# A change to a kernel

A Trainium2 kernel in Tile. Each change is traced through the code before it is run; then its result is given, and at the end why.

## The inputs

From the reference program:

~~~python
kernel_name = 'mk_prb_d1_jaxref_r4_55c6e7'
~~~

The reference program's inputs, by name, type and shape:

~~~text
L0_attn_hidden_states: float32 [4, 2048, 256]
L0_attn_Wq: float32 [256, 256]
L0_attn_Wk: float32 [256, 256]
L0_attn_Wv: float32 [256, 256]
L0_attn_conv_q: float32 [256, 4]
L0_attn_conv_k: float32 [256, 4]
L0_attn_conv_v: float32 [256, 4]
L0_attn_W_init: float32 [1, 16, 16, 16]
L0_attn_ln_gamma: float32 [16]
L0_attn_ln_beta: float32 [16]
L0_attn_Wg: float32 [256, 256]
L0_attn_Wo: float32 [256, 256]
L0_ffn_Wr: float32 [256, 16]
L0_ffn_br: float32 [16]
L0_ffn_W1: float32 [16, 256, 256]
L0_ffn_b1: float32 [16, 256]
L0_ffn_g1: float32 [16, 256]
L0_ffn_be1: float32 [16, 256]
L0_ffn_W2: float32 [16, 256, 256]
L0_ffn_b2: float32 [16, 256]
~~~

## The kernel

This version passes the check below. Parts that the changes do not touch are left out, as marked.

~~~python
from contextlib import ExitStack
import concourse.bass as bass
import concourse.tile as tile
from concourse import mybir
from concourse.masks import make_identity
from concourse._compat import with_exitstack
FP = mybir.dt.float32
I32 = mybir.dt.int32
AF = mybir.ActivationFunctionType
ALU = mybir.AluOpType
AX = mybir.AxisListType
PSUM = bass.MemoryType.PSUM
DRAM = bass.MemoryType.DRAM
PE = mybir.EngineType.PE
DVE = mybir.EngineType.DVE
P = 128
LN_EPS = 1e-5
L2_EPS = 1e-12
@with_exitstack
def titans_moe_kernel(
    ctx: ExitStack,
    tc: tile.TileContext,
    x, Wq, Wk, Wv, conv_q, conv_k, conv_v, W_init, ln_gamma, ln_beta, Wg, Wo,
    Wr, br, W1, b1, g1, be1, W2, b2,
    out,
):
    nc = tc.nc
    B, L, D = x.shape
    N = B * L
    H = W_init.shape[1]
    DK = W_init.shape[2]
    E = Wr.shape[1]
    KS = conv_q.shape[1]
    HALO = KS - 1
    BLK = 512
    NB = N // BLK
    BPB = L // BLK
    NC = BLK // P
    NTT = N // P
    HH = H // 2
    NS = (2 * N + E * (P - 1)) // P
    xf = x.rearrange("b l d -> (b l) d")
    of = out.rearrange("b l d -> (b l) d")
    SPLIT = 10
    NT = 4
    const = ctx.enter_context(tc.tile_pool(name="const", bufs=1))
    keep = ctx.enter_context(tc.tile_pool(name="keep", bufs=1))
    dram = ctx.enter_context(tc.tile_pool(name="dram", bufs=1, space=DRAM))
    pmm = ctx.enter_context(tc.tile_pool(name="pmm", bufs=6, space=PSUM))
    po = ctx.enter_context(tc.tile_pool(name="po", bufs=1, space=PSUM))
    pst = ctx.enter_context(tc.tile_pool(name="pst", bufs=1, space=PSUM))
    def bank():
        return pmm.tile([P, BLK], FP, name="mm")
    xn_d = dram.tile([N, D], FP, name="xn_d")
    slot_d = [dram.tile([P * NS, 1], I32, name=f"slot_d{j}") for j in range(NT)]
    ys_d = dram.tile([P * NS, D], FP, name="ys_d")
    res_d = dram.tile([SPLIT * BLK, D], FP, name="res_d")
    XB = 2 * BLK
    LATE = (NB - SPLIT) * XB
    SCR = NB * XB
    WSZ = E * 2 * D
    BIG = LATE + 2 * WSZ + E * D
    big = keep.tile([P, BIG], FP, name="big")
    SCRN = BIG - SCR
    scr = big[:, SCR:]
    TAIL = SCRN - 4 * BLK
    osq, sqq = (
# ... lines 68 to 71 left out
    )
    def at(off, n):
        return big[:, off : off + n]
    def block_at(i):
        return (i - SPLIT) * XB if i >= SPLIT else LATE + i * XB
    xnT = [at(block_at(i), XB).rearrange("p (a t) -> p a t", a=2) for i in range(NB)]
    w1 = at(LATE, WSZ).rearrange("p (e k) -> p e k", e=E)
    b1b = at(LATE + WSZ, E * D).rearrange("p (e k) -> p e k", e=E)
    w2 = at(LATE + WSZ + E * D, WSZ).rearrange("p (e k) -> p e k", e=E)
    def load_w(w, src, j, n, eng):
        es = slice(j * n, (j + 1) * n)
        eng.dma_start(
            out=w[:, es, :].rearrange("p e (a o) -> p e a o", a=2),
            in_=src[es].rearrange("e (a p) o -> p e a o", p=P),
        )
    def load_b1(j):
        es = bass.ts(j, E // 2)
        nc.sync.dma_start(
            out=b1b[:, es, :].rearrange("p e o -> p (e o)"),
            in_=b1[es].rearrange("e o -> (e o)").partition_broadcast(P),
        )
    ident = const.tile([P, P], FP, name="ident")
    make_identity(nc, ident)
    nhalf = const.tile([P, NC], FP, name="nhalf")
    nc.gpsimd.memset(nhalf, -0.5)
    tok = const.tile([P, NTT], I32, name="tok")
    nc.gpsimd.iota(tok, pattern=[[P, NTT]], base=0, channel_multiplier=1)
    addr_i = const.tile([P, 2, NTT], I32, name="addr_i")
    pos_i = const.tile([P, 2, NTT], I32, name="pos_i")
    wts = const.tile([P, 2, NTT], FP, name="wts")
    et_i = const.tile([1, NS], I32, name="et_i")
    g1T = const.tile([P, E, 4], FP, name="g1T")
    slots = const.tile([P, NS], I32, name="slots")
    wr = const.tile([P, 2, E], FP, name="wr")
    brT = const.tile([E, 1], FP, name="brT")
    wT = {}
    def load_weight(n, w, eng):
        j = len(wT)
        wl = at(block_at(NB - 1 - j // 2) + j % 2 * 2 * D, 2 * D).rearrange(
            "p (o i) -> p o i", o=2
        )
        wT[n] = const.tile([P, 2, D], FP, name=f"w{n}T")
        eng.dma_start(out=wl, in_=w.rearrange("(o p) i -> p o i", p=P))
        return wl
    def turn_weight(n, wl):
        pw = bank()
        for a in range(2):
            for o in range(2):
                nc.tensor.transpose(
                    pw[:, a * D + o * P : a * D + (o + 1) * P],
                    wl[:, o, bass.ts(a, P)], ident,
                )
        nc.scalar.copy(wT[n].rearrange("p a o -> p (a o)"), pw)
    cw = {n: const.tile([P, 2, KS], FP, name=f"c{n}") for n in "kqv"}
    bd = const.tile([P, P], FP, name="bd")
    nc.gpsimd.memset(bd, 1.0)
    bd3 = bd.rearrange("p (h d) -> p h d", d=DK)
    nc.gpsimd.affine_select(
        out=bd3, in_=bd3, pattern=[[-DK, HH], [0, DK]], compare_op=ALU.is_ge,
        fill=0.0, base=0, channel_multiplier=1,
    )
    nc.gpsimd.affine_select(
# ... lines 134 to 136 left out
    cz = const.tile([P, P], FP, name="cz")
# ... lines 138 to 142 left out
    ex = const.tile([P, NC, 2, P], FP, name="ex")
# ... lines 144 to 150 left out
    tiny = const.tile([P, 1], FP, name="tiny")
    nc.gpsimd.memset(tiny, LN_EPS * L2_EPS)
    tiny2 = const.tile([P, 1], FP, name="tiny2")
    nc.gpsimd.memset(tiny2, L2_EPS)
    s0c = const.tile([P, 2, DK], FP, name="s0c")
    s0 = const.tile([P, 2, P], FP, name="s0")
    gb = const.tile([P, 2], FP, name="gb")
    def load_small():
        for n, w in (("k", conv_k), ("v", conv_v), ("q", conv_q)):
            nc.scalar.dma_start(out=cw[n], in_=w.rearrange("(a p) j -> p a j", p=P))
        nc.scalar.dma_start(
            out=s0c, in_=W_init[0].rearrange("(o h) k v -> (h k) o v", o=2)
        )
        for j, w in enumerate((ln_gamma, ln_beta)):
            for h in range(HH):
                nc.sync.dma_start(
                    out=gb[bass.ts(h, DK), j : j + 1],
                    in_=w.rearrange("(d o) -> d o", o=1),
                )
    hm = const.tile([P, HH], FP, name="hm")
    par = const.tile([P, 2], FP, name="par")
    cen = const.tile([P, P], FP, name="cen")
    hv = const.tile([P, 2, 2, 32], FP, name="hv")
    nc.gpsimd.memset(hv, 0.0)
    NVZ = 2
    vzs = [const.tile([P, 2 * H * 32], FP, name=f"vz{r}") for r in range(NVZ)]
    for t in vzs:
        nc.gpsimd.memset(t, 0.0)
    halo = {n: const.tile([P, 2, HALO], FP, name=f"halo_{n}") for n in "kqv"}
    czb = cz.unsqueeze(1).to_broadcast([P, 4, P])
    bdb = bd.unsqueeze(1).to_broadcast([P, 2, P])
    def more_constants():
        for n in "kqv":
            nc.vector.tensor_scalar(
                cw[n][:, :, KS - 1], cw[n][:, :, KS - 1], 1.0, None, ALU.add
            )
        nc.vector.tensor_copy(hm, bd3[:, :, 0])
        nc.vector.tensor_reduce(par, hm.rearrange("p (r j) -> p j r", j=2), AX.X, ALU.add)
        nc.vector.scalar_tensor_tensor(cen, bd, -1.0 / DK, ident, ALU.mult, ALU.add)
        for o in range(2):
            for z, f in enumerate((1.0 / DK, LN_EPS)):
                nc.vector.tensor_scalar(
                    hv[:, z, o, bass.ts(o, HH)], hm, f, None, ALU.mult
                )
        s0m = const.tile([P, 2], FP, name="s0m")
        nc.vector.tensor_reduce(s0m, s0c, AX.X, ALU.add)
        nc.vector.scalar_tensor_tensor(
            s0c, s0m.unsqueeze(2).to_broadcast([P, 2, DK]), -1.0 / DK, s0c,
            ALU.mult, ALU.add,
        )
        for o in range(2):
            nc.vector.tensor_tensor(
                s0[:, o, :].rearrange("p (h d) -> p h d", d=DK), bd3,
                s0c[:, o, :].unsqueeze(1).to_broadcast([P, HH, DK]), ALU.mult,
            )
    TE = NTT * E
    logit = scr[:, 0:TE].rearrange("p (t e) -> p t e", e=E)
    XT = NC * D
    assert TE + 4 * XT + 2 * BLK <= SCRN
    def ln_load(i):
        o_ = TE + (i % 2) * 2 * XT
        xt = scr[:, o_ : o_ + XT].rearrange("p (c d) -> p c d", c=NC)
        nc.sync.dma_start(
            out=xt, in_=xf[bass.ts(i, BLK), :].rearrange("(c p) d -> p c d", p=P)
        )
    def ln(i, sp):
        rows = bass.ts(i, BLK)
        o_ = TE + (i % 2) * 2 * XT
        xt = scr[:, o_ : o_ + XT].rearrange("p (c d) -> p c d", c=NC)
        xn = scr[:, o_ + XT : o_ + 2 * XT].rearrange("p (c d) -> p c d", c=NC)
        o_ = TE + 4 * XT + (i % 2) * BLK
        lgT = scr[0:E, o_ : o_ + BLK]
        st = sp.tile([P, NC, 6], FP, name="st")
        mv = sp.tile([P, NC, 2], FP, name="mv")
        for c in range(NC):
            nc.vector.bn_stats(st[:, c, :], xt[:, c, :])
            nc.vector.bn_aggr(mv[:, c, :], st[:, c, :])
        ve = sp.tile([P, NC], FP, name="ve")
        nc.vector.tensor_scalar(ve, mv[:, :, 1], LN_EPS, None, ALU.add)
        rs = sp.tile([P, NC], FP, name="rs")
        nc.gpsimd.tensor_tensor(rs, ve, nhalf, ALU.pow)
        mr = sp.tile([P, NC], FP, name="mr")
        nc.vector.scalar_tensor_tensor(mr, mv[:, :, 0], -1.0, rs, ALU.mult, ALU.mult)
        for c in range(NC):
            nc.scalar.activation(
                xn[:, c, :], xt[:, c, :], AF.Identity,
                bias=mr[:, c : c + 1], scale=rs[:, c : c + 1],
            )
        nc.scalar.dma_start(
            out=xn_d[rows, :].rearrange("(c p) d -> p c d", p=P), in_=xn
        )
        if i + 2 < NB:
            ln_load(i + 2)
        for a in range(2):
            pt = bank()
            for c in range(NC):
                nc.tensor.transpose(
                    pt[:, bass.ts(c, P)], xn[:, c, bass.ts(a, P)], ident
                )
            nc.scalar.copy(xnT[i][:, a, :], pt)
        pl = bank()
        for a in range(2):
            nc.tensor.matmul(
                pl[0:E, :], wr[:, a, :], xnT[i][:, a, :], start=(a == 0), stop=(a == 1)
            )
        nc.scalar.activation(lgT, pl[0:E, :], AF.Identity, bias=brT)
        pt = bank()
        for c in range(NC):
            nc.tensor.transpose(
                pt[:, bass.ts(c, E)], lgT[:, bass.ts(c, P)], ident[:E, :E]
            )
        nc.vector.tensor_copy(
            logit[:, bass.ts(i, NC), :],
            pt[:, 0 : NC * E].rearrange("p (c e) -> p c e", e=E),
        )
    def routing(qp):
        room = {"at": TE, "end": 7 * TE}
        def take(n):
            o_ = room["at"]
            room["at"] += n
            assert room["at"] <= room["end"]
            return scr[:, o_ : o_ + n]
        def big_():
            return take(TE).rearrange("p (t e) -> p t e", e=E)
# ... lines 275 to 277 left out
        def small():
            return take(NTT)
        def over_e(t):
            return t.unsqueeze(2).to_broadcast([P, NTT, E])
# ... lines 282 to 303 left out
        )
        def first_max(src, k):
            m = small()
            nc.vector.tensor_reduce(m, src, AX.X, ALU.max)
# ... lines 308 to 333 left out
        yield
        def scan(src, n, mk):
            cur, s, r = src, 1, 0
            while s < n:
                nxt = mk(r)
                nc.vector.tensor_copy(nxt[:, 0:s], cur[:, 0:s])
                nc.vector.tensor_tensor(
                    nxt[:, s:n], cur[:, s:n], cur[:, 0 : n - s], ALU.add
                )
                yield
                cur, s, r = nxt, 2 * s, r + 1
            return cur
# ... lines 346 to 351 left out
        for j in range(2):
            pt = bank()
            nc.tensor.matmul(pt, tri, msk[:, bass.ts(j, hb), :], start=True, stop=True)
            nc.vector.tensor_tensor(
                pos[:, bass.ts(j, hb), :], pos[:, bass.ts(j, hb), :],
                pt.rearrange("p (t e) -> p t e", e=E), ALU.add,
            )
        yield
        cmpt = tot.rearrange("p t e -> p (t e)").rearrange("p (e t) -> p e t", e=E)
        nc.vector.tensor_tensor(
            cmpt, cnt.unsqueeze(2).to_broadcast([P, E, NTT]),
            io64.unsqueeze(1).to_broadcast([P, E, NTT]), ALU.is_gt,
        )
        yield
        nt = take(E)
        nc.vector.tensor_reduce(nt, cmpt, AX.X, ALU.add)
        yield
        tend = yield from scan(nt, E, lambda r: take(E))
        base = take(E)
        nc.vector.tensor_tensor(base, tend, nt, ALU.subtract)
        nc.vector.tensor_scalar(base, base, float(P), None, ALU.mult)
        nc.vector.tensor_tensor(
            pos, pos, base.unsqueeze(1).to_broadcast([P, NTT, E]), ALU.add
        )
        yield
        posf = take(2 * NTT).rearrange("p (k t) -> p k t", k=2)
        for k in range(2):
            nc.vector.tensor_tensor(t, pos, oh[k], ALU.mult)
            yield
            nc.vector.tensor_reduce(posf[:, k, :], t, AX.X, ALU.add)
            yield
        nc.vector.tensor_copy(pos_i, posf)
        lo = qp.tile([P, 2, NTT], I32, name="lo")
        nc.vector.tensor_scalar(lo, pos_i, P - 1, None, ALU.bitwise_and)
        hi = qp.tile([P, 2, NTT], I32, name="hi")
        nc.vector.tensor_scalar(hi, pos_i, 7, None, ALU.logical_shift_right)
        nc.vector.scalar_tensor_tensor(addr_i, lo, float(NS), hi, ALU.mult, ALU.add)
        yield
        room["at"], room["end"] = 2 * TE, 5 * TE
        nc.vector.tensor_tensor(t, logit, over_e(m1), ALU.subtract)
        nc.scalar.activation(t, t, AF.Exp)
# ... lines 393 to 396 left out
        sm = small()
        nc.vector.tensor_reduce(sm, t, AX.X, ALU.add)
        yield
        p1 = small()
        nc.vector.reciprocal(p1, sm)
        p2 = small()
        nc.vector.tensor_tensor(p2, e2, p1, ALU.mult)
        den = small()
        nc.vector.tensor_tensor(den, p1, p2, ALU.add)
        nc.vector.tensor_scalar(den, den, 1e-9, None, ALU.max)
        rden = small()
        nc.vector.reciprocal(rden, den)
        nc.vector.tensor_tensor(wts[:, 0, :], p1, rden, ALU.mult)
        nc.vector.tensor_tensor(wts[:, 1, :], p2, rden, ALU.mult)
        yield
        le = take(NS * E)[0:1, :].rearrange("p (s e) -> p s e", e=E)
        nc.vector.tensor_tensor(
            le, ios.unsqueeze(2).to_broadcast([1, NS, E]),
            tend[0:1, :].unsqueeze(1).to_broadcast([1, NS, E]), ALU.is_ge,
        )
        yield
        et = take(NS)[0:1, :]
        nc.vector.tensor_reduce(et, le, AX.X, ALU.add)
        nc.vector.tensor_scalar(et_i, et, float(E - 1), None, ALU.min)
        yield
    def scatter():
        for g in range(NTT):
            for k in range(2):
                tc.keep_in_program_order(nc.gpsimd.indirect_dma_start(
                    out=slot_d[(2 * g + k) % NT][:, :],
                    out_offset=bass.IndirectOffsetOnAxis(
                        ap=addr_i[:, k, g : g + 1], axis=0
                    ),
                    in_=tok[:, g : g + 1],
                    in_offset=None,
                ))
                yield
    def slot_tables(bp):
        for j in range(NT):
            sl = slots if j == 0 else bp.tile([P, NS], I32, name="sl", tag="acc")
            nc.sync.dma_start(
                out=sl, in_=slot_d[j].rearrange("(p s) o -> p (s o)", p=P)
            )
            if j > 0:
                nc.vector.tensor_tensor(slots, slots, sl, ALU.add)
    A = {}
    G = {}
    state = {}
    def over_d(t, n):
        return t.unsqueeze(2).to_broadcast([P, n, DK])
    def values(t):
        return t.rearrange("p (a s d) -> p a s d", s=4, d=DK)[:, :, 0:4:3, :]
    def project(i, n, bp):
        a_ = A.setdefault(i, {})
        zT = bp.tile([P, 2, BLK], FP, name=f"{n}T", bufs=1 if n == "v" else 2)
        a_[n] = zT
        for o in range(2):
            pp = bank()
            for a in range(2):
                nc.tensor.matmul(
                    pp, wT[n][:, a, bass.ts(o, P)], xnT[i][:, a, :],
                    start=(a == 0), stop=(a == 1),
                )
            raw = bp.tile([P, HALO + BLK], FP, name="raw")
            if i % BPB == 0:
                nc.gpsimd.memset(raw[:, 0:HALO], 0.0)
            else:
                nc.gpsimd.tensor_copy(raw[:, 0:HALO], halo[n][:, o, :])
            nc.scalar.copy(raw[:, HALO:], pp)
            acc = bp.tile([P, BLK], FP, name="acc")
            nc.scalar.activation(
                acc, pp, AF.Copy, scale=cw[n][:, o, KS - 1 : KS]
            )
            for j in range(KS - 1):
                nc.vector.scalar_tensor_tensor(
                    acc, raw[:, j : j + BLK], cw[n][:, o, j : j + 1], acc,
                    ALU.mult, ALU.add,
                )
            if i % BPB < BPB - 1:
                nc.gpsimd.tensor_copy(halo[n][:, o, :], raw[:, BLK : BLK + HALO])
            nc.scalar.activation(zT[:, o, :], acc, AF.Silu)
    def keys(i, bp):
        a_ = A[i]
        kt = bp.tile([P, NC, D], FP, name="kt")
        ss = bp.tile([P, NC, H], FP, name="ss", bufs=1)
        for u in range(2):
            pt = bank()
            for c in range(2):
                for o in range(2):
                    nc.tensor.transpose(
                        pt[:, c * D + o * P : c * D + (o + 1) * P],
                        a_["k"][:, o, bass.ts(2 * u + c, P)], ident,
                    )
            nc.scalar.copy(kt[:, 2 * u : 2 * u + 2, :].rearrange("p c d -> p (c d)"), pt)
            sq = bp.tile([P, BLK], FP, name="sqk", bufs=1)
            nc.scalar.activation(sq, pt, AF.Square)
            nc.vector.tensor_reduce(
                ss[:, 2 * u : 2 * u + 2, :].rearrange("p c h -> p (c h)"),
                sq.rearrange("p (h d) -> p h d", d=DK), AX.X, ALU.add,
            )
        a_["kt"], a_["ss"] = kt, ss
    def keys_root(i, bp):
        ss = A[i]["ss"]
        nc.scalar.activation(ss, ss, AF.Sqrt, bias=tiny2)
    def keys_rest(i, bp):
        rn = bp.tile([P, NC, H], FP, name="rn")
        nc.vector.reciprocal(rn, A[i]["ss"])
        A[i]["rn"] = rn
    def vals(i, u):
# ... lines 506 to 517 left out
        nc.vector.tensor_tensor(
            values(vz),
            pt.rearrange("p (a s d) -> p a s d", s=2, d=DK),
            over_d(rn, 2 * H).rearrange("p (a s) d -> p a s d", s=2),
            ALU.mult,
        )
        for c in range(2):
            a_["vz"].append(vz[:, c * H * 32 : (c + 1) * H * 32])
    def mask_q(g, cp):
        i, c = divmod(g, NC)
        qm = cp.tile([P, 2, 2, P], FP, name="qm")
        nc.gpsimd.tensor_tensor(
            qm, A[i]["q"][:, :, bass.ts(c, P)].unsqueeze(2).to_broadcast([P, 2, 2, P]),
            par.unsqueeze(1).unsqueeze(3).to_broadcast([P, 2, 2, P]), ALU.mult,
        )
        A[i].setdefault("qm", {})[c] = qm
    def scores(g, cp):
        i, c = divmod(g, NC)
        a_, cols = A[i], bass.ts(c, P)
        qm = a_["qm"].pop(c)
        ps = [bank() for r in range(4)]
        for o in range(2):
            for r in range(4):
                rows = bass.ts(r, 32)
                nc.tensor.matmul(
                    ps[r][:, bass.ts(o, 2 * P)], a_["k"][rows, o, cols], qm[rows, o, :, :],
                    start=True, stop=True,
                )
        sm = []
        for r in range(4):
            s = cp.tile([P, 2, 2, P], FP, name="sm", bufs=8)
            nc.vector.tensor_tensor(
                s.rearrange("p o j q -> p (o j) q"),
                ps[r].rearrange("p (z q) -> p z q", q=P), czb, ALU.mult,
            )
            sm.append(s)
        G[g] = sm
    def mix(g, bp, cp):
        i, c = divmod(g, NC)
        a_, cols, sm = A[i], bass.ts(c, P), G.pop(g)
        in_seq = g % (BPB * NC)
        vz = a_["vz"][c]
        if in_seq == 0:
            state["p"] = pst.tile([P, 2, P], FP, name="st")
            state["s"] = s0
        pu = state["p"]
        if c % 2 == 0:
            a_["pso"] = po.tile([P, 2, 2, P], FP, name="pso")
        pso = a_["pso"]
        for o in range(2):
            nc.tensor.matmul(
                pso[:, o, c % 2, :], state["s"][:, o, :], a_["q"][:, o, cols],
                start=(c % 2 == 0 and o == 0), stop=False, skip_group_check=True,
            )
        for o in range(2):
            for j in range(2):
                for r in range(4):
                    h = o * HH + 2 * r + j
                    nc.tensor.matmul(
                        pso[bass.ts(r, 32), o, c % 2, :], vz[:, bass.ts(h, 32)],
                        sm[r][:, o, j, :],
                        start=False, stop=(j == 1), skip_group_check=True,
                    )
        if in_seq == 0:
            for o in range(2):
                nc.tensor.matmul(
                    pu[:, o, :], ident, s0[:, o, :],
                    start=(o == 0), stop=False, skip_group_check=True,
                )
        if in_seq < BPB * NC - 1:
            for o in range(2):
                nc.tensor.matmul(
                    pu[:, o, :], a_["kt"][:, c, bass.ts(o, P)],
                    values(vz)[:, bass.ts(o, 4)],
                    start=False, stop=True, skip_group_check=True,
                )
            s2 = cp.tile([P, 2, P], FP, name="s")
            nc.vector.tensor_tensor(s2, pu, bdb, ALU.mult)
            state["s"] = s2
        if c == 0:
            a_["oc"] = bp.tile([P, 2, BLK], FP, name="oc", bufs=1)
        if c % 2 == 1:
            to = slice((c - 1) * P, (c + 1) * P)
            src = pso.rearrange("p o c q -> p o (c q)")
            nc.scalar.copy(a_["oc"][:, :, to], src)
            nc.scalar.activation(osq[:, :, to], src, AF.Square)
    def sums(i, cs):
        a_ = A[i]
        to = slice(cs[0] * P, (cs[-1] + 1) * P)
        for o in range(2):
            nc.scalar.activation(sqq[:, o, to], a_["q"][:, o, to], AF.Square)
        pv = bank()
        for z, t in enumerate((osq, sqq)):
            for o in range(2):
                for c in cs:
                    nc.tensor.matmul(
                        pv[bass.ts(c, 32), 0:P], hv[:, z, o, :], t[:, o, bass.ts(c, P)],
                        start=(z == 0 and o == 0), stop=(z == 1 and o == 1),
                        skip_group_check=True,
                    )
        a_["pv"] = pv
    def sums_root(i, cs, bp):
        a_ = A[i]
        rows = slice(cs[0] * 32, (cs[-1] + 1) * 32)
        if "sd" not in a_:
            a_["sd"] = bp.tile([P, P], FP, name="sd", bufs=1)
        nc.scalar.activation(
            a_["sd"][rows, :], a_["pv"][rows, 0:P], AF.Sqrt, bias=tiny[rows, :]
        )
    def norm_out(i, cs):
        a_ = A[i]
        rows = slice(cs[0] * 32, (cs[-1] + 1) * 32)
        to = slice(cs[0] * P, (cs[-1] + 1) * P)
        n = len(cs) * P
        rs = a_["sd"]
        nc.vector.reciprocal(rs[rows, :], rs[rows, :])
        oc = a_["oc"]
        for o in range(2):
            pb = bank()
            for z, c in enumerate(cs):
                nc.tensor.matmul(
                    pb[:, bass.ts(z, P)], ex[rows, c, o, :], rs[rows, :],
                    start=True, stop=True,
                )
            nc.vector.tensor_tensor(oc[:, o, to], oc[:, o, to], pb[:, 0:n], ALU.mult)
            nc.scalar.activation(
                oc[:, o, to], oc[:, o, to], AF.Identity, bias=gb[:, 1:2], scale=gb[:, 0:1]
            )
            pg = bank()
            for a in range(2):
# ... lines 648 to 650 left out
                )
            nc.vector.tensor_tensor(oc[:, o, to], oc[:, o, to], pg[:, 0:n], ALU.mult)
    def rows2(t, u):
        return t[bass.ts(u, 2 * P), :].rearrange("(c p) d -> p c d", p=P)
    def y_at(u):
        j = u % 2 + (2 if u >= SPLIT * NC // 2 else 0)
        return at(SCR + j * 4 * D, 4 * D).rearrange("p (z d) -> p z d", z=4)
    def gather(u):
        for z in range(4):
            c, k = divmod(z, 2)
            tc.keep_in_program_order(nc.gpsimd.indirect_dma_start(
                out=y_at(u)[:, z, :],
                out_offset=None,
                in_=ys_d[:, :],
                in_offset=bass.IndirectOffsetOnAxis(
                    ap=pos_i[:, k, 2 * u + c : 2 * u + c + 1], axis=0
                ),
            ))
    def experts_out(u, r):
        for z in range(4):
            c, k = divmod(z, 2)
            g = 2 * u + c
            nc.vector.scalar_tensor_tensor(
                r[:, c, :], y_at(u)[:, z, :], wts[:, k, g : g + 1], r[:, c, :],
                ALU.mult, ALU.add,
            )
        nc.sync.dma_start(out=rows2(of, u), in_=r)
    def project_out(u, cp):
        i, c = divmod(2 * u, NC)
        a_ = A[i]
        xr = cp.tile([P, 2, D], FP, name="xr")
        nc.sync.dma_start(out=xr, in_=rows2(xf, u))
        py = bank()
        for c_ in range(2):
            for o in range(2):
                nc.tensor.matmul(
                    py[:, bass.ts(c_, D)], a_["oc"][:, o, bass.ts(c + c_, P)],
                    wT["o"][:, o, :], start=(o == 0), stop=(o == 1),
                )
        nc.vector.tensor_tensor(xr, py.rearrange("p (c d) -> p c d", c=2), xr, ALU.add)
        if i < SPLIT:
            nc.sync.dma_start(out=rows2(res_d, u), in_=xr)
        else:
            gather(u)
            experts_out(u, xr)
        if c == NC - 2:
            del A[i]
    def finish_early(cp):
        for u in range(SPLIT * NC // 2):
            gather(u)
            r = cp.tile([P, 2, D], FP, name="xr")
            nc.sync.dma_start(out=r, in_=rows2(res_d, u))
            yield
            experts_out(u, r)
    def attention(first, last, bp, cp, beside):
        every = list(range(NC))
        project(first, "k", bp)
# ... lines 708 to 715 left out
        beside(-2)
        mask_q(first * NC, cp)
        project(first + 1, "k", bp)
        beside(-1)
        n = (last - first) * NC
        for st in range(n + 1):
            g = first * NC + st
            i, c = divmod(g, NC)
            more, more2 = i + 1 < last, i + 2 < last
            if c < NC - 1 and st < n:
                mask_q(g + 1, cp)
            if st < n:
                scores(g, cp)
            if st >= 1:
                mix(g - 1, bp, cp)
            if c == 0:
                if st < n:
# ... lines 733 to 744 left out
                if done:
                    norm_out(i - 1, cs)
                    for u in range(cs[0] // 2, NC // 2):
                        project_out((i - 1) * NC // 2 + u, cp)
                if more:
                    project(i + 1, "v", bp)
            elif c == 1:
                if more:
                    project(i + 1, "q", bp)
            elif c == 2:
                if more:
                    vals(i + 1, 0)
            else:
                if more:
                    mask_q(g + 1, cp)
                else:
                    sums(i, every[:2])
                    sums_root(i, every[:2], bp)
                    norm_out(i, every[:2])
                    project_out(i * NC // 2, cp)
                if more2:
                    project(i + 2, "k", bp)
            beside(st)
    with ExitStack() as ph:
        bp = ph.enter_context(tc.tile_pool(name="bp", bufs=2))
        cp = ph.enter_context(tc.tile_pool(name="cp", bufs=2))
        sp = ph.enter_context(tc.tile_pool(name="sp", bufs=2))
        qp = ph.enter_context(tc.tile_pool(name="qp", bufs=1))
        todo = {"ln": 2, "route": None, "scatter": None, "w": 0}
        ln_load(0)
        nc.scalar.dma_start(out=wr, in_=Wr.rearrange("(a p) e -> p a e", p=P))
        nc.scalar.dma_start(out=brT, in_=br.rearrange("(e o) -> e o", o=1))
# ... lines 777 to 780 left out
        wq, wg, wo = (
            load_weight(n, w, nc.sync) for n, w in (("q", Wq), ("g", Wg), ("o", Wo))
        )
        ln(0, sp)
        turn_weight("k", wk)
        more_constants()
        ln(1, sp)
        turn_weight("v", wv)
        zero_i = bp.tile([P, NS], I32, name="zero_i", tag="raw")
        nc.gpsimd.memset(zero_i, 0)
        for j in range(NT):
            nc.sync.dma_start(
                out=slot_d[j].rearrange("(p s) o -> p (s o)", p=P), in_=zero_i
            )
        for n, w in (("q", wq), ("g", wg), ("o", wo)):
            turn_weight(n, w)
        def beside(st):
            if st >= NC and st % NC == 0:
                i = st // NC - 1
                if i % 2 == 1 and i < 2 * 4:
                    load_w(w1, W1, i // 2, E // 4, nc.sync)
            if todo["ln"] < NB:
                for _ in range(2):
                    ln(todo["ln"], sp)
                    todo["ln"] += 1
                return
            if todo["route"] is None:
                todo["route"] = routing(qp)
            if todo["scatter"] is None:
                for _ in range(4):
                    if next(todo["route"], "end") == "end":
                        todo["scatter"] = scatter()
                        for j in range(3):
                            load_w(w2, W2, j, E // 4, nc.sync)
                        load_b1(1)
                        break
                return
            for _ in range(8):
                if next(todo["scatter"], "end") == "end":
                    if todo["w"] == 0:
                        slot_tables(bp)
                        todo["w"] = 1
                    break
        attention(0, SPLIT, bp, cp, beside)
        assert todo["w"] == 1
    with ExitStack() as ph:
        wp = ph.enter_context(tc.tile_pool(name="wp", bufs=1, reuse_waits="tile"))
        mp = ph.enter_context(tc.tile_pool(name="mp", bufs=3, reuse_waits="tile"))
        load_b1(0)
        load_w(w2, W2, 3, E // 4, nc.sync)
        b2b = wp.tile([P, E, D], FP, name="b2b")
        nc.scalar.dma_start(
            out=b2b.rearrange("p e o -> p (e o)"),
            in_=b2.rearrange("e o -> (e o)").partition_broadcast(P),
        )
        gl = wp.tile([E, 2, D], FP, name="gl")
        nc.sync.dma_start(out=gl[:, 0, :], in_=g1)
        nc.sync.dma_start(out=gl[:, 1, :], in_=be1)
        pg = bank()
        for j in range(2):
# ... lines 841 to 847 left out
        )
        M = {}
        def fetch(t):
            xg = mp.tile([P, D], FP, name="xg", bufs=4)
            nc.gpsimd.indirect_dma_start(
                out=xg[:, :],
                out_offset=None,
                in_=xn_d[:, :],
                in_offset=bass.IndirectOffsetOnAxis(ap=slots[:, t : t + 1], axis=0),
            )
            M[t] = {"xg": xg}
        def turn(t):
            d_ = M[t]
            pt = bank()
            for a in range(2):
                nc.tensor.transpose(pt[:, bass.ts(a, P)], d_["xg"][:, bass.ts(a, P)], ident)
            xT = mp.tile([P, 2, P], FP, name="xTs")
            nc.scalar.copy(xT.rearrange("p a t -> p (a t)"), pt[:, 0:D])
            d_["xT"] = xT
        def up(t):
            d_ = M[t]
            d_["e_pe"], d_["e_v"] = (
                nc.values_load(
                    et_i[0:1, t : t + 1], engines=(eng,), min_val=0, max_val=E - 1,
# ... lines 872 to 874 left out
            )
            e_v = d_["e_v"]
            pu = bank()
            for a in range(2):
                nc.tensor.matmul(
                    pu[:, 0:D], d_["xT"][:, a, :],
                    w1[:, bass.ds(d_["e_pe"], 1), bass.ts(a, D)].rearrange(
                        "p e o -> p (e o)"
                    ),
                    start=(a == 0), stop=(a == 1),
                )
            hs = mp.tile([P, D], FP, name="hs")
# ... lines 887 to 890 left out
            st = mp.tile([P, 6], FP, name="hst")
            nc.vector.bn_stats(st, hs)
            mv = mp.tile([P, 2], FP, name="hmv")
            nc.vector.bn_aggr(mv, st)
            ve = mp.tile([P, 1], FP, name="hve")
            nc.vector.tensor_scalar(ve, mv[:, 1:2], LN_EPS, None, ALU.add)
            rs = mp.tile([P, 1], FP, name="hrs")
            nc.gpsimd.tensor_tensor(rs, ve, nhalf[:, 0:1], ALU.pow)
            gt = mp.tile([P, 4], FP, name="gt", bufs=4)
# ... lines 900 to 903 left out
        def norm(t):
            d_ = M[t]
            hn = mp.tile([P, D], FP, name="hn")
            nc.vector.tensor_scalar(
                hn, d_["hs"], d_["mv"][:, 0:1], d_["rs"], ALU.subtract, ALU.mult
            )
            d_["hn"] = hn
        def bend(t):
            d_ = M[t]
            pt = bank()
            for a in range(2):
                nc.tensor.transpose(pt[:, bass.ts(a, P)], d_["hn"][:, bass.ts(a, P)], ident)
            hT = mp.tile([P, 2, P], FP, name="hTs")
            for a in range(2):
                nc.scalar.activation(
                    hT[:, a, :], pt[:, bass.ts(a, P)], AF.Gelu,
                    bias=d_["gt"][:, 2 + a : 3 + a], scale=d_["gt"][:, a : a + 1],
                )
            d_["hT"] = hT
        def down(t):
            d_ = M.pop(t)
            pd = bank()
            for a in range(2):
                nc.tensor.matmul(
                    pd[:, 0:D], d_["hT"][:, a, :],
                    w2[:, bass.ds(d_["e_pe"], 1), bass.ts(a, D)].rearrange(
                        "p e o -> p (e o)"
                    ),
                    start=(a == 0), stop=(a == 1),
                )
            ys = mp.tile([P, D], FP, name="ys")
            nc.vector.tensor_tensor(
                ys, pd[:, 0:D],
                b2b[:, bass.ds(d_["e_v"], 1), :].rearrange("p e o -> p (e o)"), ALU.add,
            )
            nc.sync.dma_start(out=ys_d[bass.ts(t, P), :], in_=ys)
        for t in range(-4, NS + 3):
            for part, lag in (
                (fetch, -4), (turn, -1), (up, 0), (norm, 1), (bend, 2), (down, 3),
            ):
                if 0 <= t - lag < NS:
                    part(t - lag)
    with ExitStack() as ph:
        bp = ph.enter_context(tc.tile_pool(name="bp2", bufs=2, reuse_waits="tile"))
        cp = ph.enter_context(tc.tile_pool(name="cp2", bufs=2, reuse_waits="tile"))
        early = finish_early(cp)
        def beside2(st):
            if st >= 0:
                next(early, None)
        attention(SPLIT, NB, bp, cp, beside2)
        for _ in early:
            pass
_INS = [
# ... lines 957 to 962 left out
_OUTS = [((4, 2048, 256), "float32")]
def kernel(**inputs):
    import numpy as _np
    import concourse.bacc as _bacc
    import concourse.tile as _tile
    from concourse import mybir as _mybir
    from concourse.bass_utils import run_bass_kernel_spmd as _run
    nc = _bacc.Bacc("TRN2", target_bir_lowering=False, num_devices=1)
    arrays, args = {}, []
    for name in _INS:
        a = _np.ascontiguousarray(inputs[name])
        arrays[f"in_{name}_dram"] = a
        args.append(nc.dram_tensor(f"in_{name}_dram", a.shape, _mybir.dt.from_np(a.dtype), kind="ExternalInput").ap())
    for i, (shape, dtype) in enumerate(_OUTS):
        dt = _mybir.dt.from_np(_np.dtype(dtype))
        args.append(nc.dram_tensor(f"out_{i}_dram", shape, dt, kind="ExternalOutput").ap())
# ... lines 979 to 984 left out
~~~

## The check

Each version is built for the chip and then run in the instruction-level simulator with its race detector on. The run must end, and the outputs must be finite and agree with the reference within bounds. A version can fail by a data race, a semaphore race, a deadlock, NaN or inf, wrong values, a read of memory that it has not written, or a refusal by the build. The simulator fills memory that was never written with NaN and refuses most reads of bytes that still belong to an earlier tile. Tile gives a tile its slot at its first write; tiles of one tag take their slots in the order in which the code first writes them, while other ready work may be reordered; a deadlock over slots is found when the kernel is built.

## Change 1, to the kernel above

~~~diff
--- before.py
+++ after.py
@@ -41,25 +41,27 @@
     NS = (2 * N + E * (P - 1)) // P
     xf = x.rearrange("b l d -> (b l) d")
     of = out.rearrange("b l d -> (b l) d")
-    SPLIT = 10
-    NT = 4
+    SPLIT = 12
+    LANES = 4
     const = ctx.enter_context(tc.tile_pool(name="const", bufs=1))
     keep = ctx.enter_context(tc.tile_pool(name="keep", bufs=1))
+    stp = ctx.enter_context(tc.tile_pool(name="stp", bufs=2))
     dram = ctx.enter_context(tc.tile_pool(name="dram", bufs=1, space=DRAM))
     pmm = ctx.enter_context(tc.tile_pool(name="pmm", bufs=6, space=PSUM))
     po = ctx.enter_context(tc.tile_pool(name="po", bufs=1, space=PSUM))
     pst = ctx.enter_context(tc.tile_pool(name="pst", bufs=1, space=PSUM))
     def bank():
         return pmm.tile([P, BLK], FP, name="mm")
+    RW = D + 1
     xn_d = dram.tile([N, D], FP, name="xn_d")
-    slot_d = [dram.tile([P * NS, 1], I32, name=f"slot_d{j}") for j in range(NT)]
-    ys_d = dram.tile([P * NS, D], FP, name="ys_d")
+    xs_d = dram.tile([P * NS, RW], FP, name="xs_d")
+    y_d = dram.tile([2 * N + P, D], FP, name="y_d")
     res_d = dram.tile([SPLIT * BLK, D], FP, name="res_d")
     XB = 2 * BLK
     LATE = (NB - SPLIT) * XB
     SCR = NB * XB
     WSZ = E * 2 * D
-    BIG = LATE + 2 * WSZ + E * D
+    BIG = max(LATE + 2 * WSZ + E * D, SCR + 10 * XB)
     big = keep.tile([P, BIG], FP, name="big")
     SCRN = BIG - SCR
     scr = big[:, SCR:]
@@ -94,14 +96,12 @@
     make_identity(nc, ident)
     nhalf = const.tile([P, NC], FP, name="nhalf")
     nc.gpsimd.memset(nhalf, -0.5)
-    tok = const.tile([P, NTT], I32, name="tok")
-    nc.gpsimd.iota(tok, pattern=[[P, NTT]], base=0, channel_multiplier=1)
-    addr_i = const.tile([P, 2, NTT], I32, name="addr_i")
+    row_i = const.tile([P, NTT, 2], I32, name="row_i")
+    nc.gpsimd.iota(row_i, pattern=[[2 * P, NTT], [1, 2]], base=0, channel_multiplier=2)
     pos_i = const.tile([P, 2, NTT], I32, name="pos_i")
     wts = const.tile([P, 2, NTT], FP, name="wts")
     et_i = const.tile([1, NS], I32, name="et_i")
     g1T = const.tile([P, E, 4], FP, name="g1T")
-    slots = const.tile([P, NS], I32, name="slots")
     wr = const.tile([P, 2, E], FP, name="wr")
     brT = const.tile([E, 1], FP, name="brT")
     wT = {}
@@ -381,11 +381,6 @@
             nc.vector.tensor_reduce(posf[:, k, :], t, AX.X, ALU.add)
             yield
         nc.vector.tensor_copy(pos_i, posf)
-        lo = qp.tile([P, 2, NTT], I32, name="lo")
-        nc.vector.tensor_scalar(lo, pos_i, P - 1, None, ALU.bitwise_and)
-        hi = qp.tile([P, 2, NTT], I32, name="hi")
-        nc.vector.tensor_scalar(hi, pos_i, 7, None, ALU.logical_shift_right)
-        nc.vector.scalar_tensor_tensor(addr_i, lo, float(NS), hi, ALU.mult, ALU.add)
         yield
         room["at"], room["end"] = 2 * TE, 5 * TE
         nc.vector.tensor_tensor(t, logit, over_e(m1), ALU.subtract)
@@ -419,29 +414,75 @@
         nc.vector.tensor_reduce(et, le, AX.X, ALU.add)
         nc.vector.tensor_scalar(et_i, et, float(E - 1), None, ALU.min)
         yield
+    def name(ins):
+        return ins.ins if isinstance(ins, bass.BassInstruction) else ins
+    def wait_for(ins, others):
+        for o in others:
+            tc.add_manual_dep(
+                name(ins), o.name,
+                mybir.DependencyInfo(
+                    mybir.DependencyClass.Sync, mybir.DependencyReason.DATA
+                ),
+                reason="rows of several scatters",
+            )
+    def scatter_rows(done, dst, index, src):
+        ins = nc.gpsimd.indirect_dma_start(
+            out=dst[:, :],
+            out_offset=bass.IndirectOffsetOnAxis(ap=index, axis=0),
+            in_=src,
+            in_offset=None,
+        )
+        tc.keep_in_program_order(ins)
+        ins = name(ins)
+        for j, o in enumerate(reversed(done)):
+            if j != LANES - 1:
+                tc.declare_no_dep(ins, o, reason="no two write the same row")
+        if len(done) >= LANES:
+            wait_for(ins, done[-LANES:][:1])
+        done.append(ins)
+    xs_done, y_done = [], []
+    NXT = 3
+    xt2 = [
+        at(LATE + 7 * WSZ // 4 + j * 2 * RW, 2 * RW).rearrange("p (k w) -> p k w", k=2)
+        for j in range(NXT)
+    ]
+    assert NXT * 2 * RW <= WSZ // 4
+    empty = at(LATE, RW)
+    def load_rows(g):
+        t = xt2[g % NXT]
+        nc.sync.dma_start(
+            out=t[:, :, 0:D],
+            in_=xn_d[bass.ts(g, P), :].unsqueeze(1).to_broadcast([P, 2, D]),
+        )
+        nc.gpsimd.tensor_copy(t[:, :, D : D + 1].bitcast(I32), row_i[:, g, :].unsqueeze(2))
     def scatter():
+        for g in range(NXT):
+            load_rows(g)
         for g in range(NTT):
             for k in range(2):
-                tc.keep_in_program_order(nc.gpsimd.indirect_dma_start(
-                    out=slot_d[(2 * g + k) % NT][:, :],
-                    out_offset=bass.IndirectOffsetOnAxis(
-                        ap=addr_i[:, k, g : g + 1], axis=0
-                    ),
-                    in_=tok[:, g : g + 1],
-                    in_offset=None,
-                ))
+                scatter_rows(xs_done, xs_d, pos_i[:, k, g : g + 1], xt2[g % NXT][:, k, :])
+                if k == 1 and g + NXT < NTT:
+                    load_rows(g + NXT)
                 yield
-    def slot_tables(bp):
-        for j in range(NT):
-            sl = slots if j == 0 else bp.tile([P, NS], I32, name="sl", tag="acc")
-            nc.sync.dma_start(
-                out=sl, in_=slot_d[j].rearrange("(p s) o -> p (s o)", p=P)
-            )
-            if j > 0:
-                nc.vector.tensor_tensor(slots, slots, sl, ALU.add)
+    def empty_row():
+        nc.gpsimd.memset(empty[:, 0:D], 0.0)
+        nc.gpsimd.iota(
+            empty[:, D : D + 1].bitcast(I32), pattern=[[1, 1]], base=2 * N, channel_multiplier=1
+        )
     A = {}
     G = {}
     state = {}
+    todo = {"ln": 2, "route": None, "scatter": None}
+    def tick():
+        if todo["scatter"] is not None:
+            if next(todo["scatter"], "end") == "end":
+                todo["scatter"] = None
+    def tick_behind(ins):
+        if todo["scatter"] is not None:
+            n = len(xs_done)
+            tick()
+            if len(xs_done) > n:
+                wait_for(xs_done[-1], [name(ins)])
     def over_d(t, n):
         return t.unsqueeze(2).to_broadcast([P, n, DK])
     def values(t):
@@ -475,6 +516,7 @@
             if i % BPB < BPB - 1:
                 nc.gpsimd.tensor_copy(halo[n][:, o, :], raw[:, BLK : BLK + HALO])
             nc.scalar.activation(zT[:, o, :], acc, AF.Silu)
+            tick()
     def keys(i, bp):
         a_ = A[i]
         kt = bp.tile([P, NC, D], FP, name="kt")
@@ -546,11 +588,13 @@
         sm = []
         for r in range(4):
             s = cp.tile([P, 2, 2, P], FP, name="sm", bufs=8)
-            nc.vector.tensor_tensor(
+            ins = nc.vector.tensor_tensor(
                 s.rearrange("p o j q -> p (o j) q"),
                 ps[r].rearrange("p (z q) -> p z q", q=P), czb, ALU.mult,
             )
             sm.append(s)
+            if r % 2 == 0:
+                tick_behind(ins)
         G[g] = sm
     def mix(g, bp, cp):
         i, c = divmod(g, NC)
@@ -592,8 +636,9 @@
                     start=False, stop=True, skip_group_check=True,
                 )
             s2 = cp.tile([P, 2, P], FP, name="s")
-            nc.vector.tensor_tensor(s2, pu, bdb, ALU.mult)
+            ins = nc.vector.tensor_tensor(s2, pu, bdb, ALU.mult)
             state["s"] = s2
+            tick_behind(ins)
         if c == 0:
             a_["oc"] = bp.tile([P, 2, BLK], FP, name="oc", bufs=1)
         if c % 2 == 1:
@@ -656,24 +701,28 @@
         j = u % 2 + (2 if u >= SPLIT * NC // 2 else 0)
         return at(SCR + j * 4 * D, 4 * D).rearrange("p (z d) -> p z d", z=4)
     def gather(u):
+        ins = nc.sync.dma_start(
+            out=y_at(u).rearrange("p (c k) d -> p c k d", k=2),
+            in_=y_d[u * 4 * P : (u + 1) * 4 * P, :].rearrange(
+                "(c p k) d -> p c k d", p=P, k=2
+            ),
+        )
+        wait_for(ins, y_done[-LANES:])
+    def experts_out(u, r, behind):
+        y = y_at(u)
         for z in range(4):
             c, k = divmod(z, 2)
-            tc.keep_in_program_order(nc.gpsimd.indirect_dma_start(
-                out=y_at(u)[:, z, :],
-                out_offset=None,
-                in_=ys_d[:, :],
-                in_offset=bass.IndirectOffsetOnAxis(
-                    ap=pos_i[:, k, 2 * u + c : 2 * u + c + 1], axis=0
-                ),
-            ))
-    def experts_out(u, r):
-        for z in range(4):
-            c, k = divmod(z, 2)
-            g = 2 * u + c
-            nc.vector.scalar_tensor_tensor(
-                r[:, c, :], y_at(u)[:, z, :], wts[:, k, g : g + 1], r[:, c, :],
-                ALU.mult, ALU.add,
-            )
+            w = wts[:, k, 2 * u + c : 2 * u + c + 1]
+            if behind:
+                nc.scalar.activation(y[:, z, :], y[:, z, :], AF.Copy, scale=w)
+            else:
+                nc.vector.scalar_tensor_tensor(
+                    r[:, c, :], y[:, z, :], w, r[:, c, :], ALU.mult, ALU.add
+                )
+        if behind:
+            yk = y.rearrange("p (c k) d -> p c k d", k=2)
+            for k in range(2):
+                nc.gpsimd.tensor_tensor(r, r, yk[:, :, k, :], ALU.add)
         nc.sync.dma_start(out=rows2(of, u), in_=r)
     def project_out(u, cp):
         i, c = divmod(2 * u, NC)
@@ -692,7 +741,7 @@
             nc.sync.dma_start(out=rows2(res_d, u), in_=xr)
         else:
             gather(u)
-            experts_out(u, xr)
+            experts_out(u, xr, False)
         if c == NC - 2:
             del A[i]
     def finish_early(cp):
@@ -701,7 +750,7 @@
             r = cp.tile([P, 2, D], FP, name="xr")
             nc.sync.dma_start(out=r, in_=rows2(res_d, u))
             yield
-            experts_out(u, r)
+            experts_out(u, r, True)
     def attention(first, last, bp, cp, beside):
         every = list(range(NC))
         project(first, "k", bp)
@@ -770,7 +819,6 @@
         cp = ph.enter_context(tc.tile_pool(name="cp", bufs=2))
         sp = ph.enter_context(tc.tile_pool(name="sp", bufs=2))
         qp = ph.enter_context(tc.tile_pool(name="qp", bufs=1))
-        todo = {"ln": 2, "route": None, "scatter": None, "w": 0}
         ln_load(0)
         nc.scalar.dma_start(out=wr, in_=Wr.rearrange("(a p) e -> p a e", p=P))
         nc.scalar.dma_start(out=brT, in_=br.rearrange("(e o) -> e o", o=1))
@@ -786,19 +834,16 @@
         more_constants()
         ln(1, sp)
         turn_weight("v", wv)
-        zero_i = bp.tile([P, NS], I32, name="zero_i", tag="raw")
-        nc.gpsimd.memset(zero_i, 0)
-        for j in range(NT):
-            nc.sync.dma_start(
-                out=slot_d[j].rearrange("(p s) o -> p (s o)", p=P), in_=zero_i
-            )
         for n, w in (("q", wq), ("g", wg), ("o", wo)):
             turn_weight(n, w)
         def beside(st):
-            if st >= NC and st % NC == 0:
-                i = st // NC - 1
-                if i % 2 == 1 and i < 2 * 4:
-                    load_w(w1, W1, i // 2, E // 4, nc.sync)
+            if st == 3 * NC + 1:
+                load_w(w1, W1, 0, E // 4, nc.sync)
+            for j in range(1, 4):
+                if st == (2 * j + 2) * NC:
+                    load_w(w1, W1, j, E // 4, nc.sync)
+            if st == 10 * NC:
+                load_w(w2, W2, 0, E // 4, nc.sync)
             if todo["ln"] < NB:
                 for _ in range(2):
                     ln(todo["ln"], sp)
@@ -806,28 +851,33 @@
                 return
             if todo["route"] is None:
                 todo["route"] = routing(qp)
-            if todo["scatter"] is None:
+            if todo["route"] != "done":
+                if st == NC:
+                    empty_row()
+                elif NC < st <= NC + 8:
+                    t0, t1 = (j * NS // 8 for j in (st - NC - 1, st - NC))
+                    nc.scalar.dma_start(
+                        out=xs_d[t0 * P : t1 * P, :].rearrange("(t p) w -> p t w", p=P),
+                        in_=empty.unsqueeze(1).to_broadcast([P, t1 - t0, RW]),
+                    )
                 for _ in range(4):
                     if next(todo["route"], "end") == "end":
+                        assert st >= NC + 8
+                        todo["route"] = "done"
                         todo["scatter"] = scatter()
-                        for j in range(3):
-                            load_w(w2, W2, j, E // 4, nc.sync)
-                        load_b1(1)
+                        load_w(w2, W2, 2, E // 4, nc.sync)
+                        load_b1(0)
                         break
-                return
-            for _ in range(8):
-                if next(todo["scatter"], "end") == "end":
-                    if todo["w"] == 0:
-                        slot_tables(bp)
-                        todo["w"] = 1
-                    break
         attention(0, SPLIT, bp, cp, beside)
-        assert todo["w"] == 1
+        print("scatters", len(xs_done), todo)
+        while todo["scatter"] is not None:
+            tick()
     with ExitStack() as ph:
         wp = ph.enter_context(tc.tile_pool(name="wp", bufs=1, reuse_waits="tile"))
         mp = ph.enter_context(tc.tile_pool(name="mp", bufs=3, reuse_waits="tile"))
-        load_b1(0)
-        load_w(w2, W2, 3, E // 4, nc.sync)
+        for j in (1, 3):
+            load_w(w2, W2, j, E // 4, nc.sync)
+        load_b1(1)
         b2b = wp.tile([P, E, D], FP, name="b2b")
         nc.scalar.dma_start(
             out=b2b.rearrange("p e o -> p (e o)"),
@@ -848,13 +898,9 @@
         )
         M = {}
         def fetch(t):
-            xg = mp.tile([P, D], FP, name="xg", bufs=4)
-            nc.gpsimd.indirect_dma_start(
-                out=xg[:, :],
-                out_offset=None,
-                in_=xn_d[:, :],
-                in_offset=bass.IndirectOffsetOnAxis(ap=slots[:, t : t + 1], axis=0),
-            )
+            xg = mp.tile([P, RW], FP, name="xg", bufs=10)
+            ins = nc.sync.dma_start(out=xg, in_=xs_d[bass.ts(t, P), :])
+            wait_for(ins, xs_done[-LANES:])
             M[t] = {"xg": xg}
         def turn(t):
             d_ = M[t]
@@ -936,7 +982,7 @@
                 ys, pd[:, 0:D],
                 b2b[:, bass.ds(d_["e_v"], 1), :].rearrange("p e o -> p (e o)"), ALU.add,
             )
-            nc.sync.dma_start(out=ys_d[bass.ts(t, P), :], in_=ys)
+            scatter_rows(y_done, y_d, d_["xg"][:, D : D + 1].bitcast(I32), ys)
         for t in range(-4, NS + 3):
             for part, lag in (
                 (fetch, -4), (turn, -1), (up, 0), (norm, 1), (bend, 2), (down, 3),
@@ -948,8 +994,7 @@
         cp = ph.enter_context(tc.tile_pool(name="cp2", bufs=2, reuse_waits="tile"))
         early = finish_early(cp)
         def beside2(st):
-            if st >= 0:
-                next(early, None)
+            next(early, None)
         attention(SPLIT, NB, bp, cp, beside2)
         for _ in early:
             pass
~~~

### Trace

**Step 1. The hunks, in order.**
- Constants: `SPLIT` 10 to 12, `NT` becomes `LANES`, an empty pool `stp`, and DRAM `xs_d` and `y_d` in place of `slot_d` and `ys_d`. `BIG` becomes a max.
- `row_i` replaces `tok`, `addr_i` and `slots`. `lo`, `hi` and `addr_i` leave `routing`.
- `scatter_rows`, `wait_for`, `load_rows`, `xt2` and `empty` are new. `slot_tables` goes.
- `tick` calls enter `project`, `scores` and `mix`.
- `gather` becomes a plain load from `y_d`. `experts_out` gains `behind`.
- `beside` has new times for `load_w`, `empty_row`, the `xs_d` fill and `load_b1(0)`.
- The expert phase loads w2 quarters 1 and 3 and `load_b1(1)`. `fetch` reads `xs_d`, with `xg` at 10 bufs. `down` scatters into `y_d`.
- `beside2` advances `early` on every call.

**Step 2. The numbers.** The output shape gives B=4, L=2048, D=256, so N=8192, NB=16 and NTT=64. For E, `pt.rearrange("p (t e) -> p t e", e=E)` covers 512 columns and two halves cover 64 tiles, so 32·E = 512 and E=16. Then TE=1024, WSZ=16·512=8192, E·D=4096 and XB=1024. NS=(16384+2032)//128=143.

**Step 3. The map of `big` with SPLIT=12.** LATE=(16-12)·1024=4096 and SCR=16384. BIG=max(4096+16384+4096, 16384+10240)=26624, so SCRN=10240 as before and TAIL=8192. `block_at(i)` for i<12 is 4096+1024·i.
- Blocks 0 to 7: 4096..12288. Blocks 8 to 11: 12288..16384.
- Blocks 12 to 15: 0..4096.

The diff does not touch the view lines `w1 = at(LATE, WSZ)`, `b1b = at(LATE + WSZ, E * D)` and `w2 = at(LATE + WSZ + E * D, WSZ)`. Hence:
- w1 4096..12288, each quarter 2048 wide, over blocks 0-1, 2-3, 4-5 and 6-7.
- b1b 12288..16384, half 0 over blocks 8-9 and half 1 over blocks 10-11.
- w2 16384..24576, which is scr 0..8192.

In the old map LATE was 6144: b1b was 14336..18432, half 0 over blocks 8-9 and half 1 at scr 0..2048.

**Step 4. Does `xt2` collide?** It starts at 4096+14336=18432 and takes 3·514=1542 words, inside w2 quarter 1 (18432..20480, scr 2048..4096). Quarter 1 is loaded after `attention(0, SPLIT, ...)` and the drain of `scatter`. Routing's use of scr ends before `scatter()` is created. No collision.

**Step 5. w1 loads.** Quarter 0 comes at st=13, after block 1's `norm_out` at st=8. Quarters 1 to 3 come at st=16, 24 and 32, when blocks 3, 5 and 7 have had their `norm_out` in the c==0 branch, before `beside(st)`. These are safe in program order.

**Step 6. `empty_row` at st==4.** Is the branch reached? `ln` must have made blocks 2 to 15 in seven earlier calls. Calls at -2, -1, 0..3 are six; a call in the left-out lines of `attention` would make seven. Those lines are left out, so this stays open. If it is reached, `empty` at 4096 is block 0, whose output has been finished at st=4. The fills at st 5 to 12 read it before w1 quarter 0 arrives at st=13.

**Step 7. w2 loads.** Quarter 2 (scr 4096..6144) is loaded when routing ends, and logits and work arrays are then dead. Quarter 0 (scr 0..2048) is loaded at st=40, long after. `osq` and `sqq` lie above scr 8192. These close.

**Step 8. `load_b1(0)` at the end of routing: is its memory free?** It writes b1b[:, 0:8, :], 8·256=2048 words, 12288..14336. That is exactly `xnT[8]` and `xnT[9]`. Those were written by `ln(8)` and `ln(9)` before routing began.

When does routing end? It advances 4 yields a step from about st=4, and `assert st >= NC + 8` asks for st 12 or later. The printed parts hold about 18 yields: a scan of 4, four for `posf`, and single ones. The left-out lines add some. To be harmless, routing would have to last past st=40, when block 9's last read occurs, which is about 144 yields. Also, `scatter` has 128 yields, fed by about 18 ticks a block, which presumes an early start. So the end is near st 12 to 20, with i between 3 and 5.

Who reads blocks 8 and 9 afterwards? `project(i + 2, "k", bp)` reads block 8 at i=6, c=3, st=27; `project(i + 1, "v")` at st=28 and `"q"` at st=29; block 9 four steps later. All use `xnT[i][:, a, :]` as the moving operand.

**Step 9. What does Tile do with this?** The DMA into `big` and the later matmuls touch the same tile, so the accesses are ordered as written: `ln` write, b1 write, projection read. That is no race and no stale tile, since `big` is one `keep` tile. The reads return b1 replicated over all partitions. The k, v and q of blocks 8 and 9 (sequence 2, tokens 0 to 1023) are computed from bias rows. Memory state carries into blocks 10 and 11.

**Step 10. Finite?** b1 is a finite input; the norms add `tiny2` and `tiny` before the roots, so reciprocals stay finite. An all-zero b1 gives zero attention, still wrong.

**Step 11. Remaining places.** `gather` reads `y_d` rows u·512.., in (c p k) order, matching `row_i` = 256g+2p+k. `wait_for(ins, y_done[-LANES:])` covers the last scatter of each lane, and each lane is chained through `done[-LANES:][:1]`. `fetch` does the same for `xs_d`. The index column in `xg` is int32 bits, moved by DMA unchanged.

One doubt stands: padding rows carry index 2N+p, so neighbouring fully empty tiles write the same `y_d` rows with `declare_no_dep` between them. The reason "no two write the same row" is untrue there. Nothing reads those rows, and whether the race detector resolves them at run time is not shown. For DMAs, the Trainium skill's DMA page says that two through the same engine are not ordered without a completion wait, so this is a possible race.

`tick_behind` makes a scatter wait for an already issued Vector instruction, so no cycle appears. The Pool `tensor_tensor` on `r` and `yk` reads SBUF only, as that engine requires.

**Step 12. Weighing.** The overwrite of `xnT[8]` and `xnT[9]` by `load_b1(0)` occurs on every schedule. The padding-row overlap and the unseen `beside` call are only possible faults. The forecast is finite but wrong output for the third sequence.

Verdict before the run: it gives wrong values (chance of passing: 5 in 100).

### Result

The version failed with a data race.

~~~text
RaceCondition: Single-core race (core 0)
WRITE(y_d_77) without proper synchronization with prior op WRITE(y_d_77) that updates DMASW7_49 to 528, but this WRITE only waited on DMASW7_49 >= 512. Both are SDMA packets (numbered per (queue, engine) ring, over the whole run, in the order their producers registered them): prior is packet #263 on SWDGE queue 0 (qPoolDynamic) engine 0; current is packet #264 on SWDGE queue 0 (qPoolDynamic) engine 0: same ring (engine 0), but no packet from #263 up to (not including) #264 carries DMB or WB, and a bit on the later packet itself orders nothing before it. Remedy: DMB or WB on the earlier packet  [cut]
Prior Instruction I-11969 :  PL DMACopy wait:S[DVE_49]>=1823 out=[dt.float32@y_d_77_set:[[256, 16512], [1, 256]]] in=[dt.float32@ys_11965_set:[[256, 128], [1, 256]], dt.int32@xg_11618_set+256:[[257, 128], [1, 1]], R[Pool_last_index_11967]] queue=qPoolDynamic mode=Copy oob_is_err=True cce_op=AluOpType.bypass single_packet=False ant_dge_precooked=False  update:S[DMASW7_49]+=16
Current Instruction I-12011 :  PL DMACopy wait:S[DVE_49]>=1830 out=[dt.float32@y_d_77_set:[[256, 16512], [1, 256]]] in=[dt.float32@ys_12007_set:[[256, 128], [1, 256]], dt.int32@xg_11662_set+256:[[257, 128], [1, 1]], R[Pool_last_index_12009]] queue=qPoolDynamic mode=Copy oob_is_err=True cce_op=AluOpType.bypass single_packet=False ant_dge_precooked=False  update:S[DMASW0_49]+=16
  Fil
~~~

## Trying a fix

Step 11's padding doubt is the fault: DMASW7's count 528 is its 33rd scatter, consistent with tile 135 of `down`, and the current one with tile 136; the latter waits only for 512. Neighbouring tiles need different padding rows. Step 8's `load_b1(0)` also needs mending.

~~~diff
--- before.py
+++ after.py
@@ -56,5 +56,5 @@
     xn_d = dram.tile([N, D], FP, name="xn_d")
     xs_d = dram.tile([P * NS, RW], FP, name="xs_d")
-    y_d = dram.tile([2 * N + P, D], FP, name="y_d")
+    y_d = dram.tile([2 * N + LANES * P, D], FP, name="y_d")
     res_d = dram.tile([SPLIT * BLK, D], FP, name="res_d")
     XB = 2 * BLK
@@ -467,6 +467,13 @@
     def empty_row():
         nc.gpsimd.memset(empty[:, 0:D], 0.0)
+    def fill_rows(j):
         nc.gpsimd.iota(
-            empty[:, D : D + 1].bitcast(I32), pattern=[[1, 1]], base=2 * N, channel_multiplier=1
+            empty[:, D : D + 1].bitcast(I32), pattern=[[1, 1]],
+            base=2 * N + (j % LANES) * P, channel_multiplier=1,
+        )
+        n = len(range(j, NS, 2 * LANES))
+        nc.scalar.dma_start(
+            out=xs_d.rearrange("(t p) w -> p t w", p=P)[:, j : NS : 2 * LANES, :],
+            in_=empty.unsqueeze(1).to_broadcast([P, n, RW]),
         )
     A = {}
@@ -845,4 +852,5 @@
             if st == 10 * NC:
                 load_w(w2, W2, 0, E // 4, nc.sync)
+                load_b1(0)
             if todo["ln"] < NB:
                 for _ in range(2):
@@ -856,9 +864,5 @@
                     empty_row()
                 elif NC < st <= NC + 8:
-                    t0, t1 = (j * NS // 8 for j in (st - NC - 1, st - NC))
-                    nc.scalar.dma_start(
-                        out=xs_d[t0 * P : t1 * P, :].rearrange("(t p) w -> p t w", p=P),
-                        in_=empty.unsqueeze(1).to_broadcast([P, t1 - t0, RW]),
-                    )
+                    fill_rows(st - NC - 1)
                 for _ in range(4):
                     if next(todo["route"], "end") == "end":
@@ -867,5 +871,4 @@
                         todo["scatter"] = scatter()
                         load_w(w2, W2, 2, E // 4, nc.sync)
-                        load_b1(0)
                         break
         attention(0, SPLIT, bp, cp, beside)
~~~

Tile t's padding goes to set t mod 4, and tiles four apart are chained, so no unordered pair shares a row. The eight fills cover 7·18+17=143 tiles; each index rewrite waits for the previous fill. Moving `load_b1(0)` to st=40 spares blocks 8 and 9 until their last reads. Risks are the stepped DRAM slice and tracking of interleaved fills; a value fault elsewhere may still be hidden. Chance of passing: 77 in 100.

The patched version passed the check.

The run confirms that the patched version, which was not run on a chip, passes the race detector and the output check. The spare rows cure the race. The patch adds order: each `iota` waits for the previous fill, and half of b1 is requested later. No run tested the `load_b1(0)` move alone, so wrong values from its old place remain unproven. That st=40 follows the last reads of blocks 8 and 9 rests partly on left-out lines of `attention` and `norm_out`.

## Why change 1 failed

For the race detector, writes left unordered need disjoint rows, padding that nothing reads included; the Trainium skill's DMA page agrees that one ring does not order writes. Before the change, `ys_d[bass.ts(t, P), :]` gave every tile its own rows. Now equal padding rows recur only at multiples of `LANES` tiles, which `wait_for` chains. A chip would not be harmed by the old pair, by the code: `gather` reads `y_d` rows below 2N only.

The trace in hindsight. Step 11 reached the cause, then left it open: "whether the race detector resolves them at run time is not shown". Step 12 ranked it as only possible. The 16384 assignments amount to 128 full tiles. Sixteen partial tails add about half a tile each, so about 136 of 143 are used and the last ones are normally all padding. With the untrue `declare_no_dep`, that made the race likely on ordinary data, and the check stopped there with a race, not with the wrong values of the verdict.

Steps 8 and 9, on `load_b1(0)` over `xnT[8]` and `xnT[9]`, agree with the printed addresses (12288..14336), but no run reached wrong values, and the end of routing rests partly on left-out lines. The patched version loads that half at st=40 instead. The earlier passing kernel loaded half 1, not half 0, when routing ended, and there half 1 lay at scr 0..2048.

To carry over. When a change declares that scatters need no ordering because their rows differ, check the indices of padding slots too, and compare how far apart equal indices recur with the distance at which a wait remains.
